# Batched two-layer cross-attention with layer norms and GELU feed-forward block

A Trainium2 kernel in raw Bass, and a series of changes to it. Each change is traced through the code, then its result is given.

When the kernel is built, `Plan` and the tables after it assign the steps to ticks, and each engine's block walks `range(TICKS)` and takes its share from the tables. TensorE runs the score matmul, the transposed scores `SHIFT` ticks later and the PV product `WEIGH` ticks later, with projection and feed-forward units in three fill slots around them. ScalarE computes exponentials, evacuations and Gelu, VectorE computes row maxima, low parts, evacuations and norm statistics, and GpSimd computes inverse deviations, splits and joins. The sync queue moves data through DRAM scratch into buffers that alternate by index, such as `w1_r` and `v_s`. A tick fixes only the order within one queue; semaphore counts such as `unit_ready`, `evacuated`, `g_split` and `ln_var` order the engines against each other.

## The inputs

The reference program's inputs, by name, type and shape:

~~~text
x: float32 [8, 512, 512]
ctx_1024: float32 [8, 512, 512]
L0_xattn_Wq: float32 [512, 512]
L0_xattn_Wk: float32 [512, 512]
L0_xattn_Wv: float32 [512, 512]
L1_xattn_gq: float32 [512]
L1_xattn_bq: float32 [512]
L1_xattn_gkv: float32 [512]
L1_xattn_bkv: float32 [512]
L1_xattn_Wq: float32 [512, 512]
L1_xattn_Wkv: float32 [512, 1024]
L1_xattn_Wproj: float32 [512, 512]
L1_xattn_bproj: float32 [512]
L1_xattn_gm: float32 [512]
L1_xattn_bm: float32 [512]
L1_xattn_W1: float32 [512, 2048]
L1_xattn_b1: float32 [2048]
L1_xattn_W2: float32 [2048, 512]
L1_xattn_b2: float32 [512]
~~~

## The kernel

This version passes the check below. Parts that the changes do not touch are left out, as marked.

~~~python
import numpy as np
import concourse.bass as bass
from concourse import mybir
F32 = mybir.dt.float32
F32R = mybir.dt.float32r
ACT = mybir.ActivationFunctionType
ALU = mybir.AluOpType
AX = mybir.AxisListType
P = 128
T = 512
D = 512
F = 2048
B = 8
NH = 16
DK = D // NH
FC = D // P
TC = T // P
HC = F // P
G = P // DK
SCALE = float(DK) ** -0.5
EPS = 1e-5
KQ = 3 * DK
KM = KQ + 1
VW = 2 * DK + 1
CH = NH * TC
NP = B + 1
STACK_DMAS = 4
PLACE_DMAS = 2
ROW_DMAS = TC
NCOLS = 6 * FC + HC
GQ, BQ, GKV, BKV, GM, BM = range(6)
SHIFT = 6
WEIGH = 8
POOL_CHUNK = 2
STACK_AHEAD = 6
PRE = 4
COST = {"a": 2.0, "tg": 2.0, "ht": 2.0}
def parts_of(kind):
    return 1 if kind in COST else 4
class Plan:
    def __init__(self):
        self.ticks = 0
        self.s_at, self.t_at, self.pv_at = {}, {}, {}
        self.fill = {}
        self.tick_of_s, self.tick_of_pv = {}, {}
        self.bursts = {}
        self.units, self.no, self.ends, self.hi_no = [], {}, {}, {}
        self.his = 0
        self.build()
    def unit_number(self, u):
        if u not in self.no:
            self.no[u] = len(self.units)
            self.units.append(u)
            if u[0] in ("a", "k", "q", "v", "ht"):
                self.hi_no[u] = self.his
                self.his += 1
        return self.no[u]
    def spread(self, ticks, units, front=False, behind=False):
        todo = [(u, i, COST.get(u[0], 12.0) / parts_of(u[0])) for u in units for i in range(parts_of(u[0]))]
        places = [(t, p) for t in ticks for p in ((0,) if front else (2,) if behind else (0, 1, 2))]
        total, done, at = sum(x[2] for x in todo), 0.0, 0
        for u, i, cost in todo:
            self.unit_number(u)
            at = min(len(places) - 1, int((done + cost / 2) * len(places) / total))
            t, p = places[at]
            self.fill.setdefault((t, p), []).append((*u, i))
            done += cost
            if i == parts_of(u[0]) - 1:
                self.ends[u] = (t, p)
    def core(self, first, last, tick):
        for s in range(first, last):
            at = tick + s - first
            self.s_at[at], self.t_at[at + SHIFT], self.pv_at[at + WEIGH] = s, s, s
            self.tick_of_s[s], self.tick_of_pv[s] = at, at + WEIGH
    def build(self):
        spread = self.spread
        for t, units in enumerate(([("a", 0, c) for c in range(FC)], [("a", 1, c) for c in range(FC)],
                                   [("k", 0, 0)], [("q", 0, 0)])):
            spread([t], units, front=True)
        t0 = PRE
        self.core(0, CH, t0)
        first = [("v", 0, c) for c in range(TC)]
        first += [(kind, 0, g) for g in range(1, G) for kind in "kq"]
        spread(range(t0, t0 + 10), first)
        def keys_values(b):
            units = []
            for c in range(4):
                units += [("k", b + 1, c), ("v", b + 1, c)]
                if b + 1 < B:
                    units.append(("a", 3 + b, c))
            return units
        early = [("a", 2, c) for c in range(FC)]
        for b in range(6):
            early += keys_values(b)
        drained = t0 + CH + WEIGH
        spread(range(t0 + 10, drained), early)
        late = keys_values(6) + keys_values(7)
        gap = drained
        spread([gap], [("tg", 0, g) for g in range(G - 1)] + late[:5], front=True)
        spread([gap + 1], [("tg", 0, G - 1)] + late[5:7], front=True)
        spread([gap + 2], late[7:9], front=True)
        spread([gap + 3], late[9:12], front=True)
        spread([gap + 4], [("a", 10, c) for c in range(FC)], front=True)
        spread([gap + 5], late[12:13], front=True)
        spread([gap + 6], [("q", 1, 0)], front=True)
        spread([gap + 7], late[13:15], front=True)
        self.gap = gap
        self.base = {n: gap + 8 + (n - 1) * CH for n in range(1, NP + 1)}
        self.core(CH, NP * CH, self.base[1])
        queries = [("q", 1, g) for g in range(1, G)] + late[15:] + [("a", 11, c) for c in range(FC)]
        for n in range(2, NP):
            for g in range(G):
                queries.append(("q", n, g))
                if n + 1 < NP:
                    queries.append(("a", 10 + n, g))
        base = self.base
        spread(range(base[1], base[2] + 16), queries)
        def second(n, group):
            return [("y2", n, 4 * group + t) for t in range(TC)]
        def hidden(n, group):
            return [("hid", n, 4 * group + c) for c in range(4)]
        def burst(tick, n, group, units):
            self.bursts.setdefault(tick, []).append((n, group))
            spread([tick], units, front=True)
        for n in range(2, NP + 1):
            at, old, new = base[n], n - 2, n - 1
            tail = n == NP
            outs = [("out", new, t) for t in range(TC)]
            turns = [("ht", new, c) for c in range(FC)]
            if tail:
                drain = at + WEIGH
                burst(at + 6, old, 2, second(old, 1))
                spread([at + 7], hidden(old, 3), behind=True)
                burst(drain, old, 3, second(old, 2))
                spread([drain + 1], outs, front=True)
                spread([drain + 2], second(old, 3), front=True)
                spread([drain + 3], turns, front=True)
                spread([drain + 4], hidden(new, 0), front=True)
                burst(drain + 5, new, 0, hidden(new, 1))
                burst(drain + 6, new, 1, second(new, 0))
                spread([drain + 7], hidden(new, 2), front=True)
                burst(drain + 8, new, 2, second(new, 1))
                spread([drain + 9], hidden(new, 3), front=True)
                burst(drain + 10, new, 3, second(new, 2))
                spread([drain + 11], second(new, 3), front=True)
                self.ticks = drain + 13
                continue
            if old:
                burst(at + 6, old, 2, second(old, 1)[:3])
                spread(range(at + 7, at + 25), second(old, 1)[3:] + hidden(old, 3) + outs)
                burst(at + 26, old, 3, second(old, 2)[:3])
                spread(range(at + 27, at + 41), second(old, 2)[3:] + turns + hidden(new, 0))
                burst(at + 41, new, 0, second(old, 3)[:3])
                spread(range(at + 42, at + 55), second(old, 3)[3:] + hidden(new, 1))
            else:
                spread(range(at + 16, at + 25), outs)
                spread(range(at + 27, at + 41), turns + hidden(new, 0))
                burst(at + 41, new, 0, [])
                spread(range(at + 42, at + 55), hidden(new, 1))
            burst(at + 55, new, 1, second(new, 0)[:3])
            spread(range(at + 56, at + CH + 6), second(new, 0)[3:] + hidden(new, 2))
    def end(self, *u):
        return self.ends[u][0]
PLAN = Plan()
NO = PLAN.no
TICKS = PLAN.ticks
def listed(pairs):
    out = {}
    for t, x in pairs:
        out.setdefault(t, []).append(x)
    return out
EVACUATED = {}
for _u in PLAN.units:
    _t, _p = PLAN.ends[_u]
    EVACUATED.setdefault((_t + (_p == 2), _p == 1), []).append(_u)
NORMS = [("y", b) for b in range(B)] + [("x", b) for b in range(B)] + [("h", n) for n in range(1, NP)]
NORM_NO = {u: i for i, u in enumerate(NORMS)}
KQ_NO = {u: i for i, u in enumerate(u for u in PLAN.units if u[0] in ("k", "q"))}
V_NO = {u: i for i, u in enumerate(u for u in PLAN.units if u[0] == "v")}
GELU_NO = {u: i for i, u in enumerate(u for t in sorted(PLAN.bursts) for u in PLAN.bursts[t])}
STAGED = [("y", b) for b in range(B)] + [("x", b) for b in range(1, B)]
STAGE_NO = {u: i for i, u in enumerate(STAGED)}
def transposed(kind, b):
    return ("a", 2 + b if kind == "y" else 10 + b, FC - 1)
def ready(*u):
    return NO[u] + 1
def emptied(*u):
    t, p = PLAN.ends[u]
    return t + (p == 2)
def norm_ticks(kind, i):
    if kind == "y":
        at = PRE + 5 if i == 0 else PLAN.end("a", 2 + i, 0) - 6
        return at, at + 1, at + 3
    if kind == "x":
        if i == 0:
            return PLAN.gap + 2, PLAN.gap + 2, PLAN.gap + 3
        at = PLAN.end("a", 10 + i, 0) - 6
        return at, at + 1, at + 3
    at = emptied("out", i, TC - 1)
    return at, at, at + 1
DVE_NORMS, POOL_NORMS, DVE_SCALES = [], [], []
for _u in NORMS:
    _a, _b, _c = norm_ticks(*_u)
    DVE_NORMS.append((_a, _u))
    POOL_NORMS.append((_b, _u))
    DVE_SCALES.append((_c, _u))
DVE_NORMS, POOL_NORMS, DVE_SCALES = listed(DVE_NORMS), listed(POOL_NORMS), listed(DVE_SCALES)
def group_tick(n, g):
    return PLAN.tick_of_pv[n * CH + (g + 1) * G * TC - 1]
def is_last_group(n, g):
    return g == G - 1 and n in (0, NP - 1)
INVERTS, JOINS = [], []
for _n in range(NP):
    for _g in range(G):
        _at = group_tick(_n, _g)
        if is_last_group(_n, _g):
            INVERTS += [(_at + 1, (_n, _g, s)) for s in range(4)]
            JOINS += [(_at + 1, (_n, _g, s)) for s in range(4)]
        else:
            INVERTS += [(_at + 3 + s // 2, (_n, _g, s)) for s in range(4)]
            JOINS += [(_at + 3 + s + (s > 0), (_n, _g, s)) for s in range(4)]
INVERTS, JOINS = listed(INVERTS), listed(JOINS)
WHOLE = ["wk", "wv", "wq"]
WHOLE_LOAD = {"wk": 0, "wv": PRE + 3, "wq": PRE + 11}
WHOLE_HI = listed([(PRE + 1, "wk"), (PRE + 5, "wv"), (PRE + 14, "wq")])
WHOLE_LO = listed([(PRE + 1 + c // 2, ("wk", c)) for c in range(FC)] + [(PRE + 5 + c // 2, ("wv", c))
                  for c in range(FC)] + [(PRE + 14 + c // 2, ("wq", c)) for c in range(FC)])
PIECES = 16
def piece_tick(i):
    return PRE + 19 + (i * 5) // 2
PIECE_SPLIT = listed([(piece_tick(i), i) for i in range(PIECES)])
X_SUMS = listed([(norm_ticks("x", b)[0] - 2 + t // 2, (b, t)) for b in range(1, B) for t in range(TC)])
RES_SUMS = listed([(PLAN.base[n + 1] + (10 if n == 1 else 3) + t, (n, t)) for n in range(1, NP) for t in range(TC)])
BIAS_AT = PLAN.base[2] + 8
WO_AT = PLAN.base[1] + 30
B2_SUMS = listed([(norm_ticks("h", n)[2] + 1, n) for n in range(1, NP)])
def sync_tables():
    heads, rows, places, values, stores, stage, first, second, res, outs = ([] for _ in range(10))
    for h in range(NP * NH):
        at = PLAN.tick_of_s[h * TC]
        n, g = h // NH, h % NH // G
        stored = max(PLAN.end("k", n, g), PLAN.end("q", n, g)) + 1
        heads.append((max(at - STACK_AHEAD, stored), h))
        rows.append((at + TC, h))
        at = PLAN.tick_of_pv[h * TC + TC - 1]
        places.append((at + (4 if h % G == 0 else 1), h))
    for n in range(NP):
        for g in range(G):
            at = PLAN.tick_of_pv[n * CH + g * G * TC] - 12
            values.append((max(at, max(PLAN.end("v", n, c) for c in range(TC)) + 1), (n, g)))
    for u in PLAN.units:
        if u[0] in ("k", "q", "v"):
            stores.append((PLAN.end(*u) + 1, u))
    for kind, b in STAGED[2:]:
        i = STAGE_NO[kind, b]
        freed = PLAN.end(*transposed(*STAGED[i - 2])) + 1
        stage.append((max(freed, norm_ticks(kind, b)[0] - 8), (kind, b)))
    for n in range(1, NP):
        for c in range(HC):
            before = n * HC + c - 4 - HC
            freed = PLAN.end("hid", before // HC + 1, before % HC) + 1 if before >= 0 else PLAN.base[1] + 56
            first.append((max(freed, PLAN.base[n + 1] - 8), (n, c)))
        for group in range(4):
            before = n * 4 + group - 1 - 4
            at = PLAN.base[2] + 30
            if before >= 0:
                at = PLAN.end("y2", before // 4 + 1, before % 4 * 4 + 3) + 1
            second += [(at + (c if at < PLAN.base[NP] else 0), (n, group, c)) for c in range(4)]
        res.append((PLAN.base[n + 1], n))
        if n < NP - 1:
            outs.append((PLAN.end("y2", n, 15) + 1, (n, -1)))
        else:
            outs += [(PLAN.end("y2", n, 12 + t) + 1, (n, t)) for t in range(TC)]
    return [listed(x) for x in (heads, rows, places, values, stores, stage, first, second, res, outs)]
HEADS, ROWS, PLACES, VALUES, STORES, STAGE_LOADS, W1_LOADS, W2_LOADS, RES_LOADS, OUT_STORES = sync_tables()
def by_vector(j):
    h, c = divmod(j, TC)
    return (TC - 1) * h + (c if c >= POOL_CHUNK else c + 1)
def xattn_program(nc, x, ctx, l0wq, l0wk, l0wv, wq, wk, wv, wo, w1, w2, cols, bproj, b2, ident, out):
    def scratch(name, shape):
        return nc.dram_tensor(name, shape, F32, kind="Internal").ap()
    kd = scratch("k_scratch", (NP, D, 2, T))
    qd = scratch("q_scratch", (NP, D, 2, T))
    vd = scratch("v_scratch", (NP, G, P, TC, G * VW))
    w1d = scratch("w1_scratch", (HC, P, FC * 2 * P))
    w2d = scratch("w2_scratch", (HC, P, 2 * D))
    place = [-(-nc.sbuf_base // 64) * 64]
    def sb(name, shape, dt, at=None):
        size = 4 * int(np.prod(shape[1:]))
        if at is None:
            at = place[0]
            place[0] += -(-size // 64) * 64
        return nc.alloc_sbuf_tensor_at(name, shape, dt, offset=at)
    q_st = sb("q_st", [P, G, T], F32R)
    k_st = sb("k_st", [P, G, T], F32R)
    v_s = sb("v_s", [P, 2, TC, G, VW], F32R)
    p_at = place[0]
    p_hi = sb("p_hi", [P, TC, T], F32R)
    p_lo = sb("p_lo", [P, TC, T], F32R)
    o_ab = sb("o_ab", [P, 2, T], F32)
    o_a, o_b = o_ab[:, 0], o_ab[:, 1]
    rs = sb("rs", [P, T], F32)
    rs_t = sb("rs_t", [P, T], F32)
    o_raw = sb("o_raw", [P, 2, T], F32)
    p_full = sb("p_full", [P, T], F32)
    b2_s = sb("b2_s", [P, D], F32)
    bp_s = sb("bp_s", [P, D], F32)
    id_s = sb("id_s", [P, P], F32)
    col_s = sb("col_s", [P, NCOLS], F32)
    negmax = sb("negmax", [P, 2, 32], F32R)
    negmax_t = sb("negmax_t", [P, 2, 32], F32)
    rinv = sb("rinv", [P, T // DK], F32)
    stats = sb("stats", [P, TC, 6], F32)
    mv = sb("mv", [P, 2, TC, 2], F32)
    var_e = sb("var_e", [P, TC], F32)
    rstd = sb("rstd", [P, 2, TC], F32)
    m_half = sb("m_half", [P, TC], F32)
    eps_s = sb("eps_s", [P, TC], F32)
    tgt2_at = place[0]
    tgt2 = sb("tgt2", [P, TC, D], F32)
    wo_at = place[0]
    wo_s = sb("wo_s", [P, 2, FC, D], F32R)
    oT_at = place[0]
    oT = sb("oT", [P, 2, FC, T], F32R)
    xres_at = place[0]
    xres_a = sb("xres_a", [P, TC, D], F32)
    xres_b_at = place[0]
    xres_b = sb("xres_b", [P, TC, D], F32)
    place[0] = xres_b_at + 4 * 2 * NH * VW
    ht_at = place[0]
    ht = sb("ht", [P, TC, D], F32)
    hT_at = place[0]
    hT = sb("hT", [P, 2, FC, T], F32R)
    g_at = place[0]
    g_s = sb("g_s", [P, 2, 2, 4, T], F32R)
    h_at = place[0]
    h_st = sb("h_st", [P, 2, 4, T], F32)
    w1_at = place[0]
    w1_r = sb("w1_r", [P, 4, FC, 2, P], F32R)
    w2_at = place[0]
    w2_r = sb("w2_r", [P, 4, 2, D], F32R)
    assert place[0] <= nc.sbuf_usable_end, (place[0], nc.sbuf_usable_end)
# ... lines 343 to 362 left out
    def col(k, c):
        return col_s[:, FC * k + c:FC * k + c + 1]
    ps_s = nc.alloc_psum_tensor("ps_s", [P, 2, T], F32)
    ps_t = nc.alloc_psum_tensor("ps_t", [P, 2, T], F32)
    ps_o = nc.alloc_psum_tensor("ps_o", [P, 2, T], F32)
    ps_d = nc.alloc_psum_tensor("ps_d", [P, 2, T], F32)
    def bank(u):
        return ps_d[:, NO[u] % 2]
# ... lines 371 to 393 left out
    stack_loaded = [sem(f"stack_loaded_{i}") for i in range(G)]
    v_loaded = [sem(f"v_loaded_{i}") for i in range(2)]
    row_loaded = [sem(f"row_loaded_{i}") for i in range(2)]
    consts_set = sem("consts_set")
    half_set = sem("half_set")
    s_ready = sem("s_ready")
    s_maxed = sem("s_maxed")
    max_turned = sem("max_turned")
    t_ready = sem("t_ready")
    p_exp = sem("p_exp")
    p_split = sem("p_split")
    p_pool_split = sem("p_pool_split")
    pv_done = sem("pv_done")
    o_moved = sem("o_moved")
    o_placed = [sem(f"o_placed_{j}") for j in range(G)]
    inv_own = sem("inv_own")
    inv_copied = sem("inv_copied")
    inv_ready = sem("inv_ready")
    join_own = sem("join_own")
    o_joined = sem("o_joined")
    x_summed = sem("x_summed")
    x0_summed = sem("x0_summed")
    ln_var = sem("ln_var")
    ln_eps = sem("ln_eps")
    ln_rstd = sem("ln_rstd")
    normed = sem("normed")
    res_loaded = [sem(f"res_loaded_{i}") for i in range(2)]
    bias_added = sem("bias_added")
    res_summed = sem("res_summed")
    b2_summed = sem("b2_summed")
    w1_loaded = [sem(f"w1_loaded_{i}") for i in range(4)]
    w2_loaded = [sem(f"w2_loaded_{i}") for i in range(4)]
    gelu_done = sem("gelu_done")
    g_split = sem("g_split")
    out_stored = [sem(f"out_stored_{i}") for i in range(2)]
    def rows(dram, b):
        return dram[b].rearrange("(c p) d -> p c d", p=P)
    def staged_src(kind, b):
        return rows(ctx if kind == "y" else x, b)
    whole_dram = {"wk": wk, "wv": wv, "wq": wq}
    whole_s = {"wk": wk_s, "wv": wv_s, "wq": wq_s}
    def piece_view(i, a):
        if i < PIECES // 2:
            return piece_out[:, i % 2].rearrange("p c (k a j) -> p c k a j", k=FC, a=2)[:, :, :, a]
        return piece_out[:, i % 2].rearrange("p c (a j) -> p c a j", a=2)[:, :, a]
    def piece_in(i):
        if i < PIECES // 2:
            return piece_raw[:, i % 2].rearrange("p c (k j) -> p c k j", k=FC)
        return piece_raw[:, i % 2]
    block_cm = nc.Block()
    block = block_cm.__enter__()
    @block.sync
    def _(sp):
# ... lines 447 to 459 left out
        def load_row(h):
            sp.wait_ge(max_turned, h + 1)
            for c in range(TC):
                sp.dma_start(q_st[KQ:KM, h % G, c * P:c * P + P].bitcast(F32),
                             negmax_t[c:P:32, h % 2]).then_inc(row_loaded[h % 2], 16)
        def place_head(h):
            j, done = h % G, h // G
            q = slice(j * DK, j * DK + DK)
            sp.wait_ge(o_moved, h + 1)
            if done:
                sp.wait_ge(o_joined, done)
            if h == 0:
                sp.wait_ge(consts_set, 4)
            sp.dma_start(o_ab[q], o_raw[0:2 * DK, h % 2]).then_inc(o_placed[j], 16)
            sp.dma_start(rs[q.start:q.start + 1], o_raw[2 * DK:VW, h % 2]).then_inc(o_placed[j], 16)
        def load_values(n, g):
            i = n * G + g
            if i >= 2:
                sp.wait_ge(pv_done, (i - 1) * G * TC)
            if g == 0:
                for c in range(TC):
                    j = V_NO["v", n, c]
                    sp.wait_ge(v_stored[j % 2], 16 * (j // 2 + 1))
            sp.dma_start(v_s[:, i % 2].rearrange("p c h e -> p c (h e)").bitcast(F32),
                         vd[n, g]).then_inc(v_loaded[i % 2], 16)
        def store(kind, n, i):
            sp.wait_ge(evacuated, ready(kind, n, i))
            if kind == "v":
                j = V_NO[kind, n, i]
                sp.dma_start(vd[n, :, :, i].rearrange("g p e -> p g e"),
                             v_out[:, j % 2].rearrange("p (g h) e -> p g (h e)", g=G).bitcast(F32))\
                    .then_inc(v_stored[j % 2], 16)
            else:
                j = KQ_NO[kind, n, i]
                sp.dma_start((kd if kind == "k" else qd)[n, i * P:i * P + P],
                             kq_out[:, j % 2].bitcast(F32)).then_inc(kq_stored[j % 2], 16)
        def load_stage(kind, b):
            i = STAGE_NO[kind, b]
            if i >= 2:
                sp.wait_ge(unit_ready, ready(*transposed(*STAGED[i - 2])))
            sp.dma_start(stage[:, i % 2], staged_src(kind, b)).then_inc(stage_loaded[i % 2], 16)
        def load_whole(name):
            i = WHOLE.index(name)
            if i == 0:
                sp.wait_ge(l0_split, 1)
            else:
                sp.wait_ge(whole_split, i)
            sp.dma_start(whole_raw[:], whole_dram[name]).then_inc(whole_loaded, 16)
        def load_piece(i):
            if i < 2:
                sp.wait_ge(whole_split, len(WHOLE))
            else:
                sp.wait_ge(piece_split, i - 1)
            src = w1 if i < PIECES // 2 else w2
            c = 2 * (i % (PIECES // 2))
            sp.dma_start(piece_raw[:, i % 2], src[c:c + 2].rearrange("c p e -> p c e"))\
                .then_inc(piece_loaded[i % 2], 16)
        def store_piece(i):
            sp.wait_ge(piece_split, i + 1)
            dst = w1d if i < PIECES // 2 else w2d
            c = 2 * (i % (PIECES // 2))
            sp.dma_start(dst[c:c + 2].rearrange("c p e -> p c e"), piece_out[:, i % 2].bitcast(F32))\
                .then_inc(piece_stored[i % 2], 16)
        def load_w1(n, c):
            i = (n - 1) * HC + c
            if i >= 4:
                sp.wait_ge(unit_ready, ready("hid", (i - 4) // HC + 1, (i - 4) % HC))
            elif i == 0:
                sp.wait_ge(unit_ready, ready("k", NP - 1, G - 1))
                for s in range(2):
                    sp.wait_ge(piece_stored[s], 16 * (PIECES // 2))
            sp.dma_start(w1_r[:, i % 4].rearrange("p k a j -> p (k a j)").bitcast(F32), w1d[c])\
                .then_inc(w1_loaded[i % 4], 16)
        def load_w2(n, group, c):
            i = (n - 1) * 4 + group
            if c == 0:
                if i:
                    sp.wait_ge(unit_ready, ready("y2", (i - 1) // 4 + 1, (i - 1) % 4 * 4 + 3))
                else:
                    sp.wait_ge(unit_ready, ready("v", NP - 1, TC - 1))
            sp.dma_start(w2_r[:, c].rearrange("p a j -> p (a j)").bitcast(F32), w2d[group * 4 + c])\
                .then_inc(w2_loaded[c], 16)
        def load_residual(n):
            if n >= 3:
                sp.wait_ge(out_stored[n % 2], 16 * ((n - 1) // 2))
            elif n == 1:
                for s in range(2):
                    sp.wait_ge(v_stored[s], 16 * (NP * TC // 2))
            else:
                for s in range(2):
                    sp.wait_ge(kq_stored[s], 16 * (NP * G))
            sp.dma_start(xres[n % 2][:], rows(x, n - 1)).then_inc(res_loaded[n % 2], 16)
        def store_out(n, t):
            if t < 0:
                sp.wait_ge(evacuated, ready("y2", n, 15))
                sp.dma_start(rows(out, n - 1), xres[n % 2][:]).then_inc(out_stored[n % 2], 16)
            else:
                sp.wait_ge(evacuated, ready("y2", n, 12 + t))
                sp.dma_start(rows(out, n - 1)[:, t], xres[n % 2][:, t]).then_inc(out_stored[n % 2], 16)
# ... lines 559 to 567 left out
        for tick in range(TICKS):
# ... lines 569 to 584 left out
            for n, c in W1_LOADS.get(tick, []):
                load_w1(n, c)
            for n, group, c in W2_LOADS.get(tick, []):
                load_w2(n, group, c)
            if tick == PRE:
                load_stage("y", 1)
# ... lines 591 to 598 left out
            if tick == WO_AT - 4:
                sp.wait_ge(unit_ready, ready("a", 10, FC - 1))
                sp.dma_start(wo_raw[:], wo).then_inc(wo_loaded, 16)
        last = NP - 1
        sp.wait_ge(out_stored[last % 2], 16 * (last // 2 - 1 + TC))
        sp.wait_ge(out_stored[(last - 1) % 2], 16 * (last // 2))
    @block.tensor
    def _(pe):
        def transposes(u, src):
            for t in range(TC):
                ins = nc.tensor.transpose(bank(u)[:, t * P:t * P + P], src(t), id_s[:])
            ins.then_inc(unit_ready, 1)
        def part(kind, n, c, i):
# ... lines 612 to 667 left out
            else:
                group, t = divmod(c, TC)
                done = GELU_NO[n, group]
                if t == 0:
                    if i == 0:
                        pe.wait_ge(g_split, done + 1)
                    pe.wait_ge(w2_loaded[i], 16 * ((n - 1) * 4 + group + 1))
                lhs = [g_s[:, done % 2, a, i, t * P:t * P + P] for a in range(2)]
                rhs = [w2_r[:, i, b] for b in range(2)]
# ... lines 677 to 680 left out
        def fill(tick, at):
            for kind, n, c, i in PLAN.fill.get((tick, at), []):
                part(kind, n, c, i)
        pe.wait_ge(ident_loaded, 16)
        for tick in range(TICKS):
            s = PLAN.s_at.get(tick)
            if s is not None:
# ... lines 688 to 692 left out
                nc.tensor.matmul(ps_s[:, c % 2], q_st[0:KQ, h % G, c * P:c * P + P], k_st[0:KQ, h % G],
                                 start=True, stop=True).then_inc(s_ready, 1)
            fill(tick, 0)
            s = PLAN.t_at.get(tick)
            if s is not None:
# ... lines 698 to 707 left out
                nc.tensor.matmul(ps_t[:, c % 2], k_st[0:KM, h % G, c * P:c * P + P], q_st[0:KM, h % G],
                                 start=True, stop=True).then_inc(t_ready, 1)
            fill(tick, 1)
            s = PLAN.pv_at.get(tick)
            if s is not None:
                h, c = divmod(s, TC)
                group = h // G
                if c == 0:
                    if h >= 2:
                        pe.wait_ge(o_moved, h - 1)
                    if h % G == 0:
                        pe.wait_ge(v_loaded[group % 2], 16 * (group // 2 + 1))
                if c == POOL_CHUNK:
                    pe.wait_ge(p_pool_split, h + 1)
                else:
                    pe.wait_ge(p_split, by_vector(s))
                for m, src in enumerate((p_hi, p_lo)):
                    ins = nc.tensor.matmul(ps_o[0:VW, h % 2], v_s[:, group % 2, c, h % G], src[:, c],
                                           start=(c == 0 and m == 0), stop=(c == TC - 1 and m == 1))
                ins.then_inc(pv_done, 1)
            fill(tick, 2)
    @block.scalar
    def _(act):
        def plain(u, dst, src):
            act.wait_ge(unit_ready, NO[u] + 1)
            act.activation(dst, src, ACT.Identity).then_inc(hi_ready, 1)
        def affine(u, dst, gain, bias, c):
            act.wait_ge(unit_ready, NO[u] + 1)
            act.activation(dst, bank(u), ACT.Identity, bias=col(bias, c), scale=col(gain, c))
            act.activation(bank(u), bank(u), ACT.Identity, bias=col(bias, c), scale=col(gain, c))\
                .then_inc(hi_ready, 1)
# ... lines 739 to 760 left out
        def l0_weights(name, dst, raw):
            act.wait_ge(l0_loaded[name], 16)
            act.activation(dst[:, 0], raw[:], ACT.Identity).then_inc(l0_hi, 1)
        for tick in range(TICKS):
            for u in EVACUATED.get((tick, False), []):
                evacuate(*u)
            for n, group in PLAN.bursts.get(tick, []):
                done = GELU_NO[n, group]
                act.wait_ge(evacuated, ready("hid", n, 4 * group + 3))
                act.activation(g_s[:, done % 2, 0], h_st[:, done % 2], ACT.Gelu)
                act.activation(h_st[:, done % 2], h_st[:, done % 2], ACT.Gelu).then_inc(gelu_done, 1)
            s = PLAN.t_at.get(tick)
            if s is not None:
# ... lines 774 to 785 left out
                act.activation(whole, ps_t[:, c % 2], ACT.Exp, scale=SCALE).then_inc(p_exp, 1)
            for u in EVACUATED.get((tick, True), []):
                evacuate(*u)
            s = PLAN.pv_at.get(tick)
# ... lines 790 to 807 left out
    def _(dve):
        def low(u, dst, hi, view=lambda b: b):
            dve.wait_ge(hi_ready, PLAN.hi_no[u] + 1)
            dve.tensor_tensor(dst, view(bank(u)), hi.bitcast(F32), ALU.subtract).then_inc(evacuated, 1)
# ... lines 812 to 848 left out
        def source(kind, i):
            if kind == "h":
                return xres[i % 2]
            return xt0 if (kind, i) == ("x", 0) else stage[:, STAGE_NO[kind, i] % 2]
        def statistics(kind, i):
            src, no = source(kind, i), NORM_NO[kind, i]
            if kind == "y":
                dve.wait_ge(stage_loaded[STAGE_NO[kind, i] % 2], 16 * (STAGE_NO[kind, i] // 2 + 1))
            elif kind == "x" and i:
                dve.wait_ge(x_summed, i)
            elif kind == "x":
                for t in range(TC):
                    dve.tensor_tensor(xt0[:, t], xt0[:, t], tgt2[:, t], ALU.add).then_inc(x0_summed, 1)
                dve.wait_ge(x0_summed, TC)
            else:
                dve.wait_ge(evacuated, ready("out", i, TC - 1))
            for t in range(TC):
                dve.bn_stats(stats[:, t], src[:, t])
            dve.drain()
            for t in range(TC):
                ins = dve.bn_aggr(mv[:, no % 2, t], stats[:, t])
            ins.then_inc(ln_var, 1)
        def scaled(kind, i):
            src, no = source(kind, i), NORM_NO[kind, i]
            dst = ht if kind == "h" else src
            if (kind, i) == ("y", 0):
                dve.wait_ge(unit_ready, ready("a", 0, FC - 1))
            if kind == "h":
                if i == 1:
                    dve.wait_ge(wo_split, 1)
                else:
                    dve.wait_ge(unit_ready, ready("ht", i - 1, FC - 1))
            dve.wait_ge(ln_rstd, no + 1)
            for t in range(TC):
                ins = dve.tensor_scalar(dst[:, t], src[:, t], mv[:, no % 2, t, 0:1], rstd[:, no % 2, t:t + 1],
                                        ALU.subtract, ALU.mult)
            ins.then_inc(normed, 1)
        def invert(n, g, step):
            done = n * G + g
            if step == 0:
                for j in range(G):
                    dve.wait_ge(o_placed[j], (done + 1) * (16 * PLACE_DMAS))
                dve.transpose(rs_t[:], rs[:]).then_inc(inv_own, 1)
            elif step == 1:
                dve.wait_ge(inv_own, done * 2 + 1)
                sums = rs_t[:].rearrange("p (b e) -> p b e", e=DK)[:, :, 0]
                dve.reciprocal(rinv[:], sums).then_inc(inv_own, 1)
            elif step == 2:
                dve.wait_ge(inv_own, done * 2 + 2)
                dve.tensor_copy(rs_t[:].rearrange("p (b e) -> p b e", e=DK),
                                rinv[:].unsqueeze(2).broadcast_to([P, T // DK, DK])).then_inc(inv_copied, 1)
            else:
                dve.wait_ge(inv_copied, done + 1)
                dve.transpose(rs[:], rs_t[:]).then_inc(inv_ready, 1)
        def l0_weights(name, order, dst, raw):
            dve.wait_ge(l0_hi, order)
            dve.tensor_tensor(dst[:, 1], raw[:], dst[:, 0].bitcast(F32), ALU.subtract).then_inc(l0_split, 1)
        dve.memset(k_st[KQ:KM].bitcast(F32), 1.0).then_inc(consts_set, 1)
        dve.memset(rs[:], 1.0).then_inc(consts_set, 1)
        dve.memset(rs_t[:], 1.0).then_inc(consts_set, 1)
        dve.memset(v_out[:, :, :, 2 * DK:VW].bitcast(F32), 1.0).then_inc(consts_set, 1)
        dve.memset(negmax[:].bitcast(F32), 0.0)
        dve.drain()
        for tick in range(TICKS):
            for kind, i in DVE_SCALES.get(tick, []):
                scaled(kind, i)
            s = PLAN.s_at.get(tick)
            if s is not None:
                h, c = divmod(s, TC)
                dve.wait_ge(s_ready, s + 1)
                dve.tensor_reduce(negmax[:, h % 2, c:c + 1], ps_s[:, c % 2], AX.X, ALU.max,
                                  negate=True).then_inc(s_maxed, 1)
                if c == TC - 1:
                    dve.wait_ge(s_maxed, s + 1)
                    if h >= 2:
                        dve.wait_ge(row_loaded[h % 2], 16 * ROW_DMAS * (h // 2))
                    dve.transpose(negmax_t[:, h % 2], negmax[:, h % 2].bitcast(F32)).then_inc(max_turned, 1)
            for u in EVACUATED.get((tick, False), []):
                evacuate(*u)
            s = PLAN.t_at.get(tick)
            if s is not None and s % TC != POOL_CHUNK:
                c = s % TC
                dve.wait_ge(p_exp, s + 1)
                dve.tensor_tensor(p_lo[:, c], ps_t[:, c % 2], p_hi[:, c].bitcast(F32),
                                  ALU.subtract).then_inc(p_split, 1)
            for u in EVACUATED.get((tick, True), []):
                evacuate(*u)
            for n, g, step in INVERTS.get(tick, []):
                invert(n, g, step)
            if tick == 0:
                l0_weights("l0wk", 1, l0wk_s, l0wk_raw)
            if tick == 1:
                l0_weights("l0wq", 2, l0wq_s, l0wq_raw)
            if tick == 3:
                l0_weights("l0wv", 3, l0wv_s, l0wv_raw)
            for kind, i in DVE_NORMS.get(tick, []):
                statistics(kind, i)
    @block.gpsimd
    def _(pool):
        def whole_low(name, c):
            if c == 0:
                pool.wait_ge(whole_hi, WHOLE.index(name) + 1)
            w = whole_s[name]
            ins = pool.tensor_tensor(w[:, 1, c], whole_raw[:, c], w[:, 0, c].bitcast(F32), ALU.subtract)
            if c == FC - 1:
                ins.then_inc(whole_split, 1)
        def piece(i):
            if i == 0:
                pool.wait_ge(unit_ready, ready("k", 0, G - 1))
            if i >= 2:
                pool.wait_ge(piece_stored[i % 2], 16 * (i // 2))
            pool.wait_ge(piece_loaded[i % 2], 16 * (i // 2 + 1))
            pool.tensor_copy(piece_view(i, 0), piece_in(i)).then_inc(piece_hi, 1)
            pool.wait_ge(piece_hi, i + 1)
            pool.tensor_tensor(piece_view(i, 1), piece_in(i), piece_view(i, 0).bitcast(F32), ALU.subtract)\
                .then_inc(piece_split, 1)
        def split_wo():
            pool.wait_ge(wo_loaded, 16)
            for s in range(2):
                pool.wait_ge(piece_stored[s], 16 * (PIECES // 2))
            pool.tensor_copy(wo_s[:, 0], wo_raw[:]).then_inc(wo_hi, 1)
            pool.wait_ge(wo_hi, 1)
            pool.tensor_tensor(wo_s[:, 1], wo_raw[:], wo_s[:, 0].bitcast(F32), ALU.subtract).then_inc(wo_split, 1)
        def inverse_deviation(kind, i):
            no = NORM_NO[kind, i]
            pool.wait_ge(ln_var, no + 1)
            if no:
                pool.wait_ge(ln_rstd, no)
            pool.tensor_tensor(var_e[:], mv[:, no % 2, :, 1], eps_s[:], ALU.add).then_inc(ln_eps, 1)
            pool.wait_ge(ln_eps, no + 1)
            pool.tensor_tensor(rstd[:, no % 2], var_e[:], m_half[:], ALU.pow).then_inc(ln_rstd, 1)
        def join(n, g, step):
            done = n * G + g
            if step == 0:
                for j in range(G):
                    pool.wait_ge(o_placed[j], (done + 1) * (16 * PLACE_DMAS))
                pool.tensor_tensor(o_a, o_a, o_b, ALU.add).then_inc(join_own, 1)
            elif step == 1:
                pool.wait_ge(join_own, done * 3 + 1)
                pool.wait_ge(inv_ready, done + 1)
                if n == 0:
                    if g == 0:
                        pool.wait_ge(unit_ready, ready("v", 0, TC - 1))
                    pool.tensor_tensor(o_l0[:, g], o_a, rs[:], ALU.mult).then_inc(o_joined, 1)
                    pool.sem_inc(join_own, 2)
                    return
                if g == 0:
                    pool.wait_ge(unit_ready, ready("tg", 0, G - 1) if n == 1 else ready("out", n - 1, TC - 1))
                pool.tensor_tensor(oT[:, 0, g], o_a, rs[:], ALU.mult).then_inc(join_own, 1)
            elif step == 2 and n:
                pool.tensor_tensor(o_a, o_a, rs[:], ALU.mult).then_inc(join_own, 1)
            elif step == 3 and n:
                pool.wait_ge(join_own, done * 3 + 3)
# ... lines 1002 to 1005 left out
        for tick in range(TICKS):
# ... lines 1007 to 1015 left out
            for kind, i in POOL_NORMS.get(tick, []):
                inverse_deviation(kind, i)
            for n, group in PLAN.bursts.get(tick, []):
                done = GELU_NO[n, group]
                pool.wait_ge(gelu_done, done + 1)
                pool.tensor_tensor(g_s[:, done % 2, 1], h_st[:, done % 2], g_s[:, done % 2, 0].bitcast(F32),
# ... lines 1022 to 1055 left out
def kernel(x, ctx_1024, L0_xattn_Wq, L0_xattn_Wk, L0_xattn_Wv, L1_xattn_gq, L1_xattn_bq, L1_xattn_gkv,
# ... lines 1057 to 1060 left out
    def chunked(w):
        w = np.asarray(w)
        return np.ascontiguousarray(w.reshape(-1, P, w.shape[1]).transpose(1, 0, 2))
    def columns(v):
        return np.asarray(v).reshape(-1, P).T
# ... lines 1066 to 1085 left out
    }
    nc = bacc.Bacc("TRN2", target_bir_lowering=False, num_devices=1, dynamic_dma_scratch_size=1024)
    args = [nc.dram_tensor(name, a.shape, mybir.dt.from_np(a.dtype), kind="ExternalInput").ap()
            for name, a in arrays.items()]
    out = nc.dram_tensor("out", (B, T, D), F32, kind="ExternalOutput").ap()
# ... lines 1091 to 1094 left out
~~~

## The check

Each version is built for the chip and then run in the instruction-level simulator with its race detector on. The run must end, and the outputs must be finite and agree with the reference within bounds. A version can fail by a data race (a PSUM bank conflict among them), a semaphore race, a deadlock, NaN or inf, wrong values, a read of memory that it has not written, or a refusal by the build. The simulator fills memory that was never written with NaN and refuses most reads of bytes that still belong to an earlier tile.

## Change 1, to the kernel above

~~~diff
--- before.py
+++ after.py
@@ -55,9 +55,9 @@
                 self.hi_no[u] = self.his
                 self.his += 1
         return self.no[u]
-    def spread(self, ticks, units, front=False, behind=False):
+    def spread(self, ticks, units, front=False):
         todo = [(u, i, COST.get(u[0], 12.0) / parts_of(u[0])) for u in units for i in range(parts_of(u[0]))]
-        places = [(t, p) for t in ticks for p in ((0,) if front else (2,) if behind else (0, 1, 2))]
+        places = [(t, p) for t in ticks for p in ((0,) if front else (0, 1, 2))]
         total, done, at = sum(x[2] for x in todo), 0.0, 0
         for u, i, cost in todo:
             self.unit_number(u)
@@ -130,7 +130,7 @@
             if tail:
                 drain = at + WEIGH
                 burst(at + 6, old, 2, second(old, 1))
-                spread([at + 7], hidden(old, 3), behind=True)
+                spread([at + 7], hidden(old, 3), front=True)
                 burst(drain, old, 3, second(old, 2))
                 spread([drain + 1], outs, front=True)
                 spread([drain + 2], second(old, 3), front=True)
@@ -147,13 +147,13 @@
                 continue
             if old:
                 burst(at + 6, old, 2, second(old, 1)[:3])
-                spread(range(at + 7, at + 25), second(old, 1)[3:] + hidden(old, 3) + outs)
+                spread(range(at + 7, at + 26), second(old, 1)[3:] + hidden(old, 3) + outs)
                 burst(at + 26, old, 3, second(old, 2)[:3])
                 spread(range(at + 27, at + 41), second(old, 2)[3:] + turns + hidden(new, 0))
                 burst(at + 41, new, 0, second(old, 3)[:3])
                 spread(range(at + 42, at + 55), second(old, 3)[3:] + hidden(new, 1))
             else:
-                spread(range(at + 16, at + 25), outs)
+                spread(range(at + 16, at + 26), outs)
                 spread(range(at + 27, at + 41), turns + hidden(new, 0))
                 burst(at + 41, new, 0, [])
                 spread(range(at + 42, at + 55), hidden(new, 1))
@@ -184,9 +184,6 @@
     return ("a", 2 + b if kind == "y" else 10 + b, FC - 1)
 def ready(*u):
     return NO[u] + 1
-def emptied(*u):
-    t, p = PLAN.ends[u]
-    return t + (p == 2)
 def norm_ticks(kind, i):
     if kind == "y":
         at = PRE + 5 if i == 0 else PLAN.end("a", 2 + i, 0) - 6
@@ -196,7 +193,7 @@
             return PLAN.gap + 2, PLAN.gap + 2, PLAN.gap + 3
         at = PLAN.end("a", 10 + i, 0) - 6
         return at, at + 1, at + 3
-    at = emptied("out", i, TC - 1)
+    at = PLAN.end("out", i, TC - 1)
     return at, at, at + 1
 DVE_NORMS, POOL_NORMS, DVE_SCALES = [], [], []
 for _u in NORMS:
@@ -265,7 +262,7 @@
             at = PLAN.base[2] + 30
             if before >= 0:
                 at = PLAN.end("y2", before // 4 + 1, before % 4 * 4 + 3) + 1
-            second += [(at + (c if at < PLAN.base[NP] else 0), (n, group, c)) for c in range(4)]
+            second += [(at + c, (n, group, c)) for c in range(4)]
         res.append((PLAN.base[n + 1], n))
         if n < NP - 1:
             outs.append((PLAN.end("y2", n, 15) + 1, (n, -1)))
@@ -910,8 +907,6 @@
         dve.memset(negmax[:].bitcast(F32), 0.0)
         dve.drain()
         for tick in range(TICKS):
-            for kind, i in DVE_SCALES.get(tick, []):
-                scaled(kind, i)
             s = PLAN.s_at.get(tick)
             if s is not None:
                 h, c = divmod(s, TC)
@@ -941,6 +936,8 @@
                 l0_weights("l0wq", 2, l0wq_s, l0wq_raw)
             if tick == 3:
                 l0_weights("l0wv", 3, l0wv_s, l0wv_raw)
+            for kind, i in DVE_SCALES.get(tick, []):
+                scaled(kind, i)
             for kind, i in DVE_NORMS.get(tick, []):
                 statistics(kind, i)
     @block.gpsimd
@@ -972,8 +969,6 @@
         def inverse_deviation(kind, i):
             no = NORM_NO[kind, i]
             pool.wait_ge(ln_var, no + 1)
-            if no:
-                pool.wait_ge(ln_rstd, no)
             pool.tensor_tensor(var_e[:], mv[:, no % 2, :, 1], eps_s[:], ALU.add).then_inc(ln_eps, 1)
             pool.wait_ge(ln_eps, no + 1)
             pool.tensor_tensor(rstd[:, no % 2], var_e[:], m_half[:], ALU.pow).then_inc(ln_rstd, 1)
~~~

The change moves `hidden(old, 3)` to the front of its tail tick, lengthens the `outs` ranges, takes "h" norm ticks from `PLAN.end`, staggers all W2 loads, runs `scaled` later in the tick and drops a `ln_rstd` wait. Two things are to be checked: whether VectorE issues each `out` evacuation before the `statistics` that awaits its `evacuated` count, and whether each `pow` reads `var_e` before its next overwrite.

With `at` 148, the last part of `("out", 1, 3)` lies at cost 46.5 of 48, index 29 of 30 places in `range(at + 16, at + 26)`: tick 173, slot 2. `EVACUATED` files slot 2 under tick 174, but `PLAN.end` puts `statistics("h", 1)` in tick 173, so VectorE would wait on an evacuation behind it. The stagger closes another circle: `load_w2(7, 3, 0)`, tick 605, waits for `("y2", 7, 11)`, which needs `load_w2(7, 2, 3)`, tick 606.

Norms `("y", 0)` and `("y", 1)` get ticks (9, 10, 12) and (11, 12, 14). GpSimd's `pow` of the first reads `var_e` in tick 10; the add of the second overwrites it in tick 12, waiting for `ln_var` at 2. VectorE raises that in tick 11, ahead of `scaled("y", 0)`, tick 12, where it awaits `ln_rstd`. The count carries no completion of `pow`, so the write races with the read, long before tick 173.

A chip keeps this order: the Trainium skill's "GPSIMD Engine Reference" has each core finish its share first, and both use the same partitions.

Verdict: it fails with a data race.

Result: the version failed with a data race.

~~~text
RaceCondition: Single-core race (core 0)
WRITE(var_e_68) without proper synchronization with prior op READ(var_e_68) which is Pool instruction #15, but this WRITE is only synchronized with Pool instructions through #14.
Prior Instruction I-21662 :  PL TensorTensor wait:S[ln_eps]>=1 out=[dt.float32@rstd_69_set:[[8, 128], [1, 4]]] in=[dt.float32@var_e_68_set:[[4, 128], [1, 4]], dt.float32@m_half_70_set:[[4, 128], [1, 4]]] op=AluOpType.pow  update:S[ln_rstd]++1
Current Instruction I-21669 :  PL TensorTensor wait:S[ln_var]>=2 out=[dt.float32@var_e_68_set:[[4, 128], [1, 4]]] in=[dt.float32@mv_67_set+9:[[16, 128], [2, 4]], dt.float32@eps_s_71_set:[[4, 128], [1, 4]]] op=AluOpType.add  update:S[ln_eps]++1
~~~

## Change 2, to the kernel above

~~~diff
--- before.py
+++ after.py
@@ -55,9 +55,9 @@
                 self.hi_no[u] = self.his
                 self.his += 1
         return self.no[u]
-    def spread(self, ticks, units, front=False, behind=False):
+    def spread(self, ticks, units, front=False):
         todo = [(u, i, COST.get(u[0], 12.0) / parts_of(u[0])) for u in units for i in range(parts_of(u[0]))]
-        places = [(t, p) for t in ticks for p in ((0,) if front else (2,) if behind else (0, 1, 2))]
+        places = [(t, p) for t in ticks for p in ((0,) if front else (0, 1, 2))]
         total, done, at = sum(x[2] for x in todo), 0.0, 0
         for u, i, cost in todo:
             self.unit_number(u)
@@ -130,7 +130,7 @@
             if tail:
                 drain = at + WEIGH
                 burst(at + 6, old, 2, second(old, 1))
-                spread([at + 7], hidden(old, 3), behind=True)
+                spread([at + 7], hidden(old, 3), front=True)
                 burst(drain, old, 3, second(old, 2))
                 spread([drain + 1], outs, front=True)
                 spread([drain + 2], second(old, 3), front=True)
~~~

The change drops the `behind` option of `spread` and places the tail's `hidden(old, 3)` in the first fill slot of tick `at + 7` instead of the last. Two things are to be checked: whether the `hid` matmuls, queued ahead of that tick's PV matmuls, wait on nothing that depends on those, and whether `h_st[:, done % 2]` is free when their evacuation writes it.

With `at` 596, the four units go to tick 603, slot 0. They consume `w1_r` slices and the `ps_d` banks picked by `NO[u] % 2`. `W1_LOADS` puts `load_w1(7, 12)` to `load_w1(7, 15)` in ticks 594 to 602, each one tick after the `hid` unit it waits for. `EVACUATED` files the units under `(603, False)`, which ScalarE's loop takes ahead of its `PLAN.pv_at` work and VectorE's loop ahead of its `INVERTS`. The banks therefore turn over without tick 603's PV product, whose own `p_split` comes from VectorE's tick 601.

`GELU_NO[7, 3]` is 27, so the evacuation fills slot 1 of `h_st`, last used by number 25, the burst of `(7, 1)` in tick 587. GpSimd's split of that burst waits for `gelu_done` at 26, hence for both Gelu activations. `("y2", 7, 4)`, in tick 602, runs `pe.wait_ge(g_split, done + 1)` with 26. By the Trainium skill's "TensorE: Matmul & The Clock Gate", matmuls start in program order, so the `hid` results of tick 603 exist only after the slot's last reader has finished.

Verdict: it passes the check.

Result: the version passed the check.

## Change 3, to the kernel above

~~~diff
--- before.py
+++ after.py
@@ -153,7 +153,7 @@
                 burst(at + 41, new, 0, second(old, 3)[:3])
                 spread(range(at + 42, at + 55), second(old, 3)[3:] + hidden(new, 1))
             else:
-                spread(range(at + 16, at + 25), outs)
+                spread(range(at + 16, at + 26), outs)
                 spread(range(at + 27, at + 41), turns + hidden(new, 0))
                 burst(at + 41, new, 0, [])
                 spread(range(at + 42, at + 55), hidden(new, 1))
~~~

The change lengthens by one tick, to `range(at + 16, at + 26)`, the range over which `outs` is spread when `old` is zero. Two things are to be checked: whether `statistics` and `inverse_deviation` for the first "h" norm wait on nothing queued behind them on their own engines, and whether `scaled` fills `ht` before the transposes in `turns`, placed from `at + 27`, read it.

With `at` 148, the last part of `outs` lies at cost 46.5 of 48, index 29 of 30 places: tick 173, slot 2. `EVACUATED` files it under `(174, False)`, and `emptied` returns 174. In tick 174 VectorE takes that evacuation, then `INVERTS` steps 0 and 1, then `statistics("h", 1)`. Step 0 waits for `o_placed` at 288, from heads placed by tick 172; `place_head` there needs `o_joined` at 8, from joins listed up to tick 162. GpSimd's `inverse_deviation`, also tick 174, waits for `ln_var` at 17 and for `ln_rstd` at 16, its own earlier `pow`. Both waits are fed from ahead.

`scaled("h", 1)` falls in tick 175, and `("ht", 1, 0)` takes slot 0 of the same tick. Ticks do not order two engines; `normed`, raised after the fourth `tensor_scalar`, counts the filled `ht`. `DVE_SCALES` opens VectorE's tick 175, ahead of its `s_ready` wait, so `scaled` needs no matmul queued behind the transposes. Its `ln_rstd` at 17 comes from GpSimd's tick 174, so `ht` fills while TensorE stands at slot 0.

Verdict: it passes the check.

Result: the version passed the check.
